# A change to a kernel

A Trainium2 kernel in raw Bass. Each change is traced through the code before it is run; then its result is given, and at the end why.

## The inputs

The reference program's inputs, by name, type and shape:

~~~text
x: float32 [16, 64, 256]
ctx_2048: float32 [16, 64, 256]
mask_BxSxS2_ff0: float32 [16, 64, 64]
g_xattn: float32 [2]
g_ffn: float32 [2]
L0_xattn_Wq: float32 [256, 256]
L0_xattn_bq: float32 [256]
L0_xattn_Wk: float32 [256, 256]
L0_xattn_bk: float32 [256]
L0_xattn_Wv: float32 [256, 256]
L0_xattn_bv: float32 [256]
L0_ffn_w_gate: float32 [1024, 256]
L0_ffn_w_up: float32 [1024, 256]
L0_ffn_w_down: float32 [256, 1024]
L0_ffn_ln_weight: float32 [1024]
L1_xattn_ln_w: float32 [256]
L1_xattn_ln_b: float32 [256]
L1_xattn_wq: float32 [2048, 256]
L1_xattn_wq_scale: float32 []
L1_xattn_q_in_scale: float32 [256]
L1_xattn_wqx: float32 [2048, 256]
L1_xattn_wqx_scale: float32 []
L1_xattn_qx_in_scale: float32 [256]
L1_xattn_wk: float32 [1024, 256]
L1_xattn_wk_scale: float32 []
L1_xattn_k_in_scale: float32 [256]
L1_xattn_wv: float32 [1024, 256]
L1_xattn_wv_scale: float32 []
L1_xattn_v_in_scale: float32 [256]
L1_xattn_w_kv_x: float32 [2048, 256]
L1_xattn_qln_w: float32 [128]
L1_xattn_qln_b: float32 [128]
L1_xattn_kln_w: float32 [128]
L1_xattn_kln_b: float32 [128]
L1_xattn_qxln_w: float32 [128]
L1_xattn_qxln_b: float32 [128]
L1_xattn_kxln_w: float32 [128]
L1_xattn_kxln_b: float32 [128]
L1_xattn_wproj: float32 [256, 4096]
L1_xattn_proj_w_scale: float32 []
L1_xattn_proj_in_scale: float32 []
L1_xattn_proj_smooth: float32 [4096]
L1_ffn_W1: float32 [7, 256, 256]
L1_ffn_Wg: float32 [7, 256, 256]
L1_ffn_W2: float32 [7, 256, 256]
L1_ffn_Ws1: float32 [256, 256]
L1_ffn_Wsg: float32 [256, 256]
L1_ffn_Ws2: float32 [256, 256]
L1_ffn_gate_w: float32 [256, 7]
L1_ffn_gate_b: float32 [7]
L1_ffn_biases: float32 [7]
~~~

## The kernel

This version passes the check below. Parts that the changes do not touch are left out, as marked.

~~~python
from contextlib import ExitStack, contextmanager
import concourse.bass as bass
from concourse import mybir
F32 = mybir.dt.float32
F32R = mybir.dt.float32r
BF16 = mybir.dt.bfloat16
U16 = mybir.dt.uint16
ALU = mybir.AluOpType
ACT = mybir.ActivationFunctionType
AX = mybir.AxisListType
P = 128
BATCH, SEQ, E = 16, 64, 256
TOK = BATCH * SEQ
TILES = TOK // P
KT = E // P
ST = 4
GROUPS = TILES // ST
INNER = 1024
HEADS, KV, D = 16, 8, 128
# ... lines 20 to 38 left out
def flamingo_program(nc, t):
    ctx = ExitStack()
    with ctx:
        def sb(name, shape, dt=F32):
            return ctx.enter_context(nc.sbuf_tensor(name, shape, dt))
        k = {
# ... lines 45 to 51 left out
            "inv": sb("inv", [P, 4 * KT]),
        }
        with ExitStack() as right, ExitStack() as left:
# ... lines 55 to 58 left out
            freed = (2, 3, 5, 6)
            ctx_out = OutputWeights(nc, "x", *([w[i][:].rearrange("p c (h f) -> p (c h) f", f=E) for i in freed] for w in (slots.hi, slots.lo)),
                                    [slots.lo_at[i] for i in freed], HEADS * D, range(4))
            k["kvx"] = nc.dram_tensor("kvx_rows", (TILES, P, 2 * KV * D), F32, kind="Internal").ap()
# ... lines 63 to 68 stand in the diff
    CH = 512
    COUNT = 9
    def __init__(self, nc, c):
        def each(name, n, shape):
            tensors = [c.enter_context(nc.sbuf_tensor(f"{name}{i}", shape, F32R)) for i in range(n)]
            return tensors, [nc.sbuf_base - (n - i) * KT * self.CH * 4 for i in range(n)]
        self.hi, self.hi_at = each("w_hi", self.COUNT, [P, KT, self.CH])
        self.lo, self.lo_at = each("w_lo", self.COUNT, [P, KT, self.CH])
        self.p_hi, self.p_hi_at = each("p_hi", 4, [P, 4, E])
        self.p_lo, self.p_lo_at = each("p_lo", 4, [P, 4, E])
class PassWeights:
    CH = 512
    def __init__(self, nc, c, k, slots, kinds, places, cross):
        self.nc, self.k, self.cross, self.kinds = nc, k, cross, kinds
        L = self.L = "x" if cross else "c"
        def sb(name, shape, dt=F32):
            return c.enter_context(nc.sbuf_tensor(f"{L}_{name}", shape, dt))
# ... lines 86 to 91 left out
    def semaphores(self, take):
        L = self.L
# ... lines 94 to 112 left out
    def load(self, sp, t, n):
        kind, i = self.kinds[n]
        source = {"q": "L1_wqxT" if self.cross else "L1_wqT", "k": "L1_wkT", "v": "L1_wvT"}[kind]
        sp.dma_start(self.raw[n][:], t[source][:, i * self.CH:(i + 1) * self.CH].rearrange("(c p) f -> p c f", p=P)).then_inc(self.loaded[n], 16)
    def scale(self, dve):
        V = self.nc.vector
# ... lines 119 to 122 left out
        V.reciprocal(self.ismooth[:], self.smooth[:]).then_inc(self.scales, 1)
# ... lines 124 to 127 left out
    def mean(self, dve, n):
        V, s = self.nc.vector, self.sums[:, n, :]
        dve.wait_ge(self.loaded[n], 16)
        V.tensor_reduce(s, self.raw[n][:].rearrange("p c (h d) -> p (c h) d", d=D), AX.X, ALU.add).then_inc(self.sum_done, 1)
        dve.wait_ge(self.sum_done, self.centred_count(n))
        V.tensor_scalar(s, s, 1.0 / D, None, ALU.mult).then_inc(self.mean_done, 1)
    def centre(self, pool, n):
        pool.wait_ge(self.mean_done, self.centred_count(n))
        heads = self.raw[n][:].rearrange("p c (h d) -> p (c h) d", d=D)
        self.nc.gpsimd.tensor_tensor(heads, heads, bcast(self.sums[:, n, :], 2, D), ALU.subtract).then_inc(self.centred, 1)
    def high(self, act, n):
# ... lines 139 to 144 left out
        for c_ in range(KT):
            last = self.nc.scalar.activation(self.hi[n][:, c_, :], self.raw[n][:, c_, :], ACT.Copy, scale=self.sc[:, "qkv".index(kind), c_:c_ + 1])
        last.then_inc(self.hi_done, 1)
    def low(self, dve, n, earlier=False):
        if not earlier:
            dve.wait_ge(self.hi_done, n + 1)
        for c_ in range(KT):
            last = self.nc.vector.scalar_tensor_tensor(self.lo[n][:, c_, :], self.raw[n][:, c_, :], self.sc[:, "qkv".index(self.kinds[n][0]), c_:c_ + 1],
                                                       self.hi[n][:, c_, :].bitcast(F32), ALU.mult, ALU.subtract)
        last.then_inc(self.lo_done, 1)
class OutputWeights:
    CH = 512
# ... lines 157 to 162 left out
    def load(self, sp, t, i):
        at = self.first + i * self.CH
        sp.dma_start(self.raw[i][:], t["L1_wprojT"][at:at + self.CH, :].rearrange("(h d) f -> d h f", d=D)).then_inc(self.loaded[i], 16)
    def high(self, act, i):
        act.wait_ge(self.loaded[i], 16)
        self.nc.scalar.activation(self.hi[i], self.raw[i][:], ACT.Copy).then_inc(self.hi_done, 1)
    def low(self, pool, i):
        pool.wait_ge(self.hi_done, self.order.index(i) + 1)
        self.nc.gpsimd.tensor_tensor(self.lo[i], self.raw[i][:], self.hi[i].bitcast(F32), ALU.subtract).then_inc(self.lo_done, 1)
class Experts:
# ... lines 173 to 176 left out
    def __init__(self, nc, c, take, k, slots, qkT_at, banks, outputs):
        self.nc, self.k = nc, k
        def sb(name, shape, dt=F32):
            return c.enter_context(nc.sbuf_tensor("m_" + name, shape, dt))
# ... lines 181 to 190 left out
        self.xn, self.xnT = over("xn", [P, 2, E], xq_at + 8 * KB), over("xnT", [P, 2, KT, P], xq_at + 10 * KB)
# ... lines 192 to 232 left out
    def high(self, act, i):
        e, m = divmod(i, 3)
        act.wait_ge(self.raw_loaded[i % self.RING], 16 * (i // self.RING + 1))
        if e >= self.SETS:
            act.wait_ge(self.q["y_done"], 2 * (self.last_unit(e - self.SETS) + 1))
        self.nc.scalar.activation(self.w_hi[e % self.SETS][m][:], self.raw[i % self.RING][:], ACT.Copy).then_inc(self.q["w_hi_done"], 1)
    def low(self, pool, i):
        e, m = divmod(i, 3)
        pool.wait_ge(self.q["w_hi_done"], i + 1)
        self.nc.gpsimd.tensor_tensor(self.w_lo[e % self.SETS][m][:], self.raw[i % self.RING][:], self.w_hi[e % self.SETS][m][:].bitcast(F32),
                                     ALU.subtract).then_inc(self.q["w_lo_done"], 1)
    def moments(self, dve, j):
        V, q, u = self.nc.vector, self.q, j % 2
# ... lines 246 to 258 left out
    def normalise(self, dve, j):
        u = j % 2
        dve.wait_ge(self.q["rs_done"], j + 1)
        if j >= 2:
            dve.wait_ge(self.q["turned"], j - 1)
        self.nc.vector.tensor_scalar(self.xn[:, u, :], self.k["x"][:, j, :], self.mv[:, u, 0:1], self.rs[:, u:u + 1],
                                     ALU.subtract, ALU.mult).then_inc(self.q["normed"], 1)
    def turn(self, pe, j, bank):
        pe.wait_ge(self.q["normed"], j + 1)
        if j > 0:
            pe.wait_ge(self.q["lg_done"], j)
        for c_ in range(KT):
            last = self.nc.tensor.transpose(bank[:, c_ * P:(c_ + 1) * P], self.xn[:, j % 2, c_ * P:(c_ + 1) * P], self.k["ident"][:])
        last.then_inc(self.q["turned"], 1)
    def keep(self, act, j, bank):
        act.wait_ge(self.q["turned"], j + 1)
# ... lines 275 to 277 left out
        turned = bank[:, 0:E].rearrange("p (c n) -> p c n", c=KT)
        self.nc.scalar.activation(self.xnT[:, j % 2], turned, ACT.Copy).then_inc(self.q["xnT_done"], 1)
        self.nc.scalar.activation(self.xT_hi[:, :, j * P:(j + 1) * P], turned, ACT.Copy).then_inc(self.q["xhi_done"], 1)
    def rest(self, pool, j):
        pool.wait_ge(self.q["xhi_done"], j + 1)
        for c_ in range(KT):
# ... lines 284 to 290 left out
        for c_ in range(KT):
            last = self.nc.tensor.matmul(bank[:, E:E + self.X], self.xnT[:, j % 2, c_, :], self.gw[:, c_, :], start=c_ == 0, stop=c_ == KT - 1)
        last.then_inc(self.q["logits_done"], 1)
    def keep_logits(self, dve, j, bank):
# ... lines 295 to 298 left out
        self.nc.vector.tensor_tensor(self.lg[:, j, :], bank[:, E:E + self.X], self.gb[:], ALU.add).then_inc(self.q["lg_done"], 1)
    def less_max(self, dve, s):
        V, q, r = self.nc.vector, self.q, slice(s * ST, (s + 1) * ST)
        dve.wait_ge(q["lg_done"], (s + 1) * ST)
        V.tensor_reduce(self.mx[:, r], self.lg[:, r, :], AX.X, ALU.max).then_inc(q["mx_done"], 1)
        dve.wait_ge(q["mx_done"], s + 1)
        V.tensor_tensor(self.lg[:, r, :], self.lg[:, r, :], bcast(self.mx[:, r], 2, self.X), ALU.subtract).then_inc(q["sub_done"], 1)
    def exponent(self, act, s):
        r = slice(s * ST, (s + 1) * ST)
        act.wait_ge(self.q["sub_done"], s + 1)
        self.nc.scalar.activation(self.lg[:, r, :], self.lg[:, r, :], ACT.Exp).then_inc(self.q["exp_done"], 1)
    def route(self, dve, s):
        V, q, X, r = self.nc.vector, self.q, self.X, slice(s * ST, (s + 1) * ST)
# ... lines 312 to 315 left out
        V.reciprocal(sm, sm).then_inc(q["rec_done"], 1)
# ... lines 317 to 338 left out
        V.reciprocal(sm, sm).then_inc(q["wr_done"], 1)
# ... lines 340 to 360 left out
        for c_ in range(KT):
# ... lines 362 to 392 left out
    def hidden(self, dve, n, f):
        dve.wait_ge(self.q["silu_done"], n * KT + f + 1)
        dve.wait_ge(self.q["g_done"], n * KT + f + 1)
        if n > 0:
            dve.wait_ge(self.q["hlo_done"], (n - 1) * KT + f + 1)
        self.nc.vector.tensor_tensor(self.h[:, f, :], self.silu[:, f, :], self.first[f][1][:], ALU.mult).then_inc(self.q["h_done"], 1)
# ... lines 399 to 413 left out
class Norms:
    def __init__(self, nc, c, take, k):
        def sb(name, shape):
            return c.enter_context(nc.sbuf_tensor("ln_" + name, shape, F32))
# ... lines 418 to 423 left out
    def moments(self, dve, n, twice=False):
        V, u = self.nc.vector, n % 2
# ... lines 426 to 433 left out
    def apply(self, dve, n, out):
        dve.wait_ge(self.rstd_done, n + 1)
        for j in range(ST):
            self.nc.vector.tensor_scalar(out(j), self.tile(n, j), self.mv[:, n % 2, j, 0:1], self.rstd[:, n % 2, j:j + 1],
                                         ALU.subtract, ALU.mult).then_inc(self.normed, 1)
    def tile(self, n, j):
        return self.k["x"][:, (n % GROUPS) * ST + j, :]
    def on_pool(self, pool, n):
        pool.wait_ge(self.ve_done, n + 1)
        self.nc.gpsimd.tensor_tensor(self.rstd[:, n % 2, :], self.ve[:, n % 2, :], self.k["half"][:, 0:ST], ALU.pow).then_inc(self.rstd_done, 1)
class Ternary:
    def __init__(self, nc, c, take, k, values, raw, wsum):
        def sb(name, shape, dt=F32):
            return c.enter_context(nc.sbuf_tensor("tern_" + name, shape, dt))
        self.nc, self.k, self.values, self.raw, self.wsum = nc, k, values, raw, wsum
        self.colsum, self.mean, self.inverse = sb("colsum", [P, 3]), sb("mean", [P, 3]), sb("inverse", [P, 3])
# ... lines 450 to 457 left out
    def column_sum(self, act, n):
        act.wait_ge(self.loaded[n], 16)
        self.nc.scalar.activation(self.values[n][:], self.raw[n][:], ACT.Abs, accum_out=self.colsum[:, n:n + 1]).then_inc(self.colsum_done, 1)
# ... lines 461 to 463 left out
    def means(self, dve):
        dve.wait_ge(self.wsum_done, 1)
        self.nc.vector.tensor_scalar(self.mean[:], self.wsum[:, 0:3], 1.0 / (E * INNER), QUANT_EPS, ALU.mult, ALU.max).then_inc(self.mean_done, 1)
        dve.wait_ge(self.mean_done, 1)
        self.nc.vector.reciprocal(self.inverse[:], self.mean[:]).then_inc(self.inverse_done, 1)
    def scale(self, act, n):
        act.wait_ge(self.inverse_done, 1)
        self.nc.scalar.activation(self.raw[n][:], self.raw[n][:], ACT.Identity, scale=self.inverse[:, n:n + 1],
                                  bias=self.k["magic"][:, 0:1]).then_inc(self.scaled, 1)
    def clip(self, dve, n):
        V = self.nc.vector
        dve.wait_ge(self.scaled, n + 1)
        V.tensor_scalar(self.values[n][:], self.raw[n][:], MAGIC, 1.0, ALU.subtract, ALU.min).then_inc(self.clipped, 1)
        dve.wait_ge(self.clipped, n + 1)
        V.tensor_scalar(self.values[n][:], self.values[n][:], -1.0, None, ALU.max).then_inc(self.rounded, 1)
def front(nc, t, k, weights, slots):
    with phase_semaphores(nc) as take, ExitStack() as c:
        FC = INNER // P
        N = ST * P
        W = 4 * KT
        UNITS = GROUPS * W
        def sb(name, shape, dt=F32):
            return c.enter_context(nc.sbuf_tensor("f_" + name, shape, dt))
# ... lines 487 to 498 left out
        xn = sb("xn", [P, GROUPS, ST, E])
# ... lines 500 to 508 left out
        lw, lb, ins, inv = sb("lw", [P, KT]), sb("lb", [P, KT]), sb("ins", [P, W]), k["inv"]
# ... lines 510 to 518 left out
        CH, KC = 512, 2 * KV * D // 512
        ctxT = over("ctxT", [P, KT, TOK], slots.p_hi_at[0])
        kept = over("kept", [P, 4, CH], slots.p_hi_at[2])
        w_ctx = over("w_ctx", [P, KC, KT, CH], slots.p_lo_at[0])
        ctx_sums = sb("ctx_sums", [P, 2, 8])
        k["ctxT"], k["w_ctx"] = ctxT, w_ctx
        PRODUCTS = [(tile, chunk) for chunk in (2, 3, 0) for tile in range(TILES)]
        EARLY = 16
        RING = 8
        yb, kb = over("yb", [P, RING, N], at["h"], BF16), over("kb", [P, 2, N], at["h"] + 8 * KB, BF16)
        big = over("big", [P, 2, N], at["h"] + 10 * KB, BF16)
# ... lines 530 to 536 stand in the diff
        HALF = FC // 2
        tq = [bank[2:4], bank[2:4]]
        ln = Norms(nc, c, take, k)
        tern = Ternary(nc, c, take, k, values, raw, bank[7])
        wg, wu = (w[:].rearrange("p (c f) -> p c f", c=KT) for w in tern.values[:2])
        wd = tern.values[2][:].rearrange("p (c f) -> p c f", c=FC)
        names = ("consts_made", "x_loaded0", "x_loaded1", "qk_loaded", "v_loaded", "gate_loaded", "gate_made", "lnw_loaded", "ln_loaded",
                 "turned", "xnT_done", "qk_done", "qk_kept", "v_done", "v_kept", "sc_done", "masked", "max_done", "sub_done",
# ... lines 545 to 548 left out
                 "ins_done", "qturned", "lnT_done", "over_done", "clipped", "power_done", "lift_done", "big_done",
                 "ctx_loaded", "wctx_loaded0", "wctx_loaded1", "wctx_loaded2", "wctx_loaded3", "csum_done", "cmean_done", "ccentred",
                 "ctx_done", "ctx_kept", "stored0", "stored1", "stored2", "stored3")
# ... lines 552 to 557 left out
        weights.semaphores(take)
        block = c.enter_context(nc.Block())
        @block.sync
        def _(sp):
# ... lines 562 to 566 left out
            for dst, src in ((lw, 'L1_ln_w'), (lb, 'L1_ln_b')):
                sp.dma_start(dst[:], t[src]).then_inc(q['ln_loaded'], 16)
# ... lines 569 to 580 left out
            for n, src in enumerate(('L1_q_in_scale', 'L1_k_in_scale', 'L1_v_in_scale', 'L1_qx_in_scale')):
                sp.dma_start(ins[:, n * KT:(n + 1) * KT], t[src]).then_inc(q['ln_loaded'], 16)
            weights.load(sp, t, 3)
            sp.dma_start(w_ctx[:, 1], t['L1_wkvxT'][:, 1 * CH:2 * CH].rearrange('(c p) f -> p c f', p=P)).then_inc(q[f'wctx_loaded{1}'], 16)
            sp.dma_start(w_ctx[:, 2], t['L1_wkvxT'][:, 2 * CH:3 * CH].rearrange('(c p) f -> p c f', p=P)).then_inc(q[f'wctx_loaded{2}'], 16)
            sp.dma_start(w_ctx[:, 0], t['L1_wkvxT'][:, 0 * CH:1 * CH].rearrange('(c p) f -> p c f', p=P)).then_inc(q[f'wctx_loaded{0}'], 16)
            for n in range(4, len(weights.kinds)):
                weights.load(sp, t, n)
            sp.dma_start(ctxT[:], t['ctxT'].rearrange('(c p) n -> p c n', p=P)).then_inc(q['ctx_loaded'], 16)
            sp.dma_start(w_ctx[:, 3], t['L1_wkvxT'][:, 3 * CH:4 * CH].rearrange('(c p) f -> p c f', p=P)).then_inc(q[f'wctx_loaded{3}'], 16)
            sp.dma_start(lnw[:], t['L0_lnw'].rearrange('(o n) -> o n', o=1).broadcast_to([P, INNER])).then_inc(q['lnw_loaded'], 16)
            for e, (tile, chunk) in enumerate(PRODUCTS):
                sp.wait_ge(q['ctx_kept'], e + 1)
                sp.dma_start(k['kvx'][tile, :, chunk * CH:(chunk + 1) * CH], kept[:, e % 4, :]).then_inc(stored[e % 4], 16)
# ... lines 595 to 599 left out
        def _(pool):
            G = nc.gpsimd
            def weigh(s, j):
                pool.wait_ge(q["ssq_done"], s * ST + j + 1)
                G.tensor_tensor(h[:, s, j, :], h[:, s, j, :], lnw[:], ALU.mult).then_inc(q["hw_done"], 1)
            def centre_context(n):
                pool.wait_ge(q["cmean_done"], n + 1)
                heads = w_ctx[:, n].rearrange("p c (h d) -> p (c h) d", d=D)
                G.tensor_tensor(heads, heads, bcast(ctx_sums[:, n, :], 2, D), ALU.subtract).then_inc(q["ccentred"], 1)
            def rms(s):
                pool.wait_ge(q["ms_done"], s + 1)
                G.tensor_tensor(r[:, s, :], ms[:, s, :], k["half"][:, 0:ST], ALU.pow).then_inc(q["r_done"], 1)
            G.memset(k['half'][:], -0.5).then_inc(q['consts_made'], 1)
# ... lines 613 to 637 stand in the diff
            weigh(1, 1)
            weigh(1, 2)
            weigh(1, 3)
            rms(1)
            centre_context(1)
            ln.on_pool(pool, 4)
            ln.on_pool(pool, 5)
        @block.vector
        def _(dve):
# ... lines 647 to 652 left out
            def less_max(s):
# ... lines 654 to 663 left out
            def divide(s):
# ... lines 665 to 669 left out
                V.reciprocal(rc[:, s], sm[:, s]).then_inc(q["rec_done"], 1)
# ... lines 671 to 673 left out
            def add_attention(s):
# ... lines 675 to 681 left out
            def largest(s):
                dve.wait_ge(ln.normed, (GROUPS + s) * ST + ST)
                V.tensor_reduce(am[:, s], xn[:, s], AX.X, ALU.max, apply_absolute_value=True).then_inc(q["am_done"], 1)
            def token_scales(s):
# ... lines 686 to 688 left out
                V.reciprocal(sx[:, s], am[:, s]).then_inc(q["sx_done"], 1)
            def round_tokens(s):
                dve.wait_ge(q["sx_done"], s + 1)
                for j in range(ST):
                    V.tensor_scalar(xn[:, s, j, :], xn[:, s, j, :], sx[:, s, j:j + 1], MAGIC, ALU.mult, ALU.add).then_inc(q["rnd_done"], 1)
            def product_scales(s):
                dve.wait_ge(q["inv_done"], s + 1)
                dve.wait_ge(tern.mean_done, 1)
                V.tensor_scalar(dg[:, s], am[:, s], tern.mean[:, 0:1], None, ALU.mult).then_inc(q["d_done"], 1)
                V.tensor_scalar(du[:, s], am[:, s], tern.mean[:, 1:2], None, ALU.mult).then_inc(q["d_done"], 1)
            def hidden(s, n):
# ... lines 700 to 705 left out
            def hidden_largest(s, j):
                dve.wait_ge(q["hw_done"], s * ST + j + 1)
                V.tensor_reduce(ah[:, s, j:j + 1], h[:, s, j, :], AX.X, ALU.max, apply_absolute_value=True).then_inc(q["ah_done"], 1)
            def mean_square(s):
                dve.wait_ge(q["ssq_done"], s * ST + ST)
                V.tensor_scalar(ms[:, s], ssq[:, s], 1.0 / INNER, RMS_EPS, ALU.mult, ALU.add).then_inc(q["ms_done"], 1)
            def hidden_scales(s):
# ... lines 713 to 718 left out
                V.reciprocal(hinv[:, s], hm[:, s]).then_inc(q["hinv_done"], 1)
                V.tensor_scalar(od[:, s], hm[:, s], tern.mean[:, 2:3], k["gate"][:, 2:3], ALU.mult, ALU.mult).then_inc(q["hinv_done"], 1)
# ... lines 721 to 726 left out
            def add_ffn(s):
                for j in range(ST):
                    tile, i = k["x"][:, s * ST + j, :], s * ST + j
                    dve.wait_ge(q["y_done"], i + 1)
                    V.scalar_tensor_tensor(tile, yp[i % 2][:, 0:E], od[:, s, j:j + 1], tile, ALU.mult, ALU.add).then_inc(q["ffn_done"], 1)
                dve.wait_ge(q["ffn_done"], s * ST + ST)
            def context_mean(n):
                dve.wait_ge(q[f"wctx_loaded{n}"], 16)
                V.tensor_reduce(ctx_sums[:, n, :], w_ctx[:, n].rearrange("p c (h d) -> p (c h) d", d=D), AX.X, ALU.add).then_inc(q["csum_done"], 1)
                dve.wait_ge(q["csum_done"], n + 1)
                V.tensor_scalar(ctx_sums[:, n, :], ctx_sums[:, n, :], 1.0 / D, None, ALU.mult).then_inc(q["cmean_done"], 1)
            def round_two(u0):
# ... lines 739 to 751 left out
                for u in two:
                    s, w = u // W, u % W
                    dve.wait_ge(q["big_done"], u + 1)
# ... lines 755 to 846 stand in the diff
            round_two(2)
            ln.apply(dve, 5, lambda j: qn[:, 1, j, :])
            round_two(4)
        @block.scalar
        def _(act):
            A = nc.scalar
            def keep_tokens(s):
                act.wait_ge(q["turned"], s + 1)
                for c_ in range(KT):
                    A.activation(anT[:, s, c_, :], tp[c_][:], ACT.Copy).then_inc(q["xnT_done"], 1)
            def keep_qk(s, n):
                dst, bias = ((qT, bq), (kT, bk))[n]
                for f in range(KT):
                    act.wait_ge(q["qk_done"], s * 4 + n * 2 + f + 1)
                    A.activation(dst[:, s, f, :], qk[f][:], ACT.Identity, bias=bias[:, f:f + 1]).then_inc(q["qk_kept"], 1)
            def exponent(s):
                act.wait_ge(q["sub_done"], s + 1)
                for b in range(2):
                    rows = slice(b * SEQ, (b + 1) * SEQ)
                    A.activation(probs[rows, s, :, b * SEQ:(b + 1) * SEQ], s_[rows, s], ACT.Exp).then_inc(q["exp_done"], 1)
# ... lines 867 to 869 left out
            def keep_integers(s):
                for c_ in range(KT):
                    act.wait_ge(q["xturned"], s * KT + c_ + 1)
                    if s == 0 and c_ == 0:
                        act.wait_ge(q["o_done"], GROUPS * 2)
                    A.activation(xqT[:, s, c_, :], turned[c_][:], ACT.Identity, bias=k["unmagic"][:, 0:1]).then_inc(q["xqT_done"], 1)
            def gated(s, n):
# ... lines 877 to 882 left out
                A.activation(silu[:, i % 2, :], gp[i % 2][:], ACT.Silu, scale=dg[:, s, n // 2:n // 2 + 1]).then_inc(q["silu_done"], 1)
            def square(s, j):
                i = s * ST + j
                act.wait_ge(q["h_done"], 2 * i + 2)
                if i > 0:
                    act.wait_ge(q["ssq_done"], i)
                A.activation(junk[:], h[:, s, j, :], ACT.Square, accum_out=ssq[:, s, j:j + 1]).then_inc(q["ssq_done"], 1)
            def keep_hidden(s, j):
# ... lines 891 to 897 left out
            def keep_context(e):
                act.wait_ge(q["ctx_done"], e + 1)
                if e >= 4:
                    act.wait_ge(stored[e % 4], 16 * (e // 4))
                A.activation(kept[:, e % 4, :], context_bank(e)[:], ACT.Copy).then_inc(q["ctx_kept"], 1)
            def weigh_tokens(s):
                act.wait_ge(q["ln_loaded"], 96)
                act.wait_ge(q["qturned"], s + 1)
                for c_ in range(KT):
                    A.activation(lnT[s][:, c_, :], tq[s][c_][:], ACT.Identity, bias=lb[:, c_:c_ + 1],
                                 scale=lw[:, c_:c_ + 1]).then_inc(q["lnT_done"], 1)
            def over_scale(u):
                s, w = u // W, u % W
                act.wait_ge(q["ins_done"], 1)
# ... lines 912 to 915 left out
                A.activation(out, lnT[s][:, w % KT, :], ACT.Copy, scale=inv[:, w:w + 1]).then_inc(q["over_done"], 1)
            act.wait_ge(q['consts_made'], 7)
            keep_tokens(0)
# ... lines 919 to 1013 stand in the diff
        def _(pe):
            T = nc.tensor
            def turn(s):
                if s > 0:
                    pe.wait_ge(q["xnT_done"], s * KT)
                for j in range(ST):
                    pe.wait_ge(ln.normed, s * ST + j + 1)
                    for c_ in range(KT):
                        last = T.transpose(tp[c_][:, j * P:(j + 1) * P], an[:, s, j, c_ * P:(c_ + 1) * P], k["ident"][:])
                last.then_inc(q["turned"], 1)
# ... lines 1024 to 1066 left out
            def turn_integers(s):
                pe.wait_ge(q["rnd_done"], s * ST + ST)
                for c_ in range(KT):
# ... lines 1070 to 1073 left out
                    else:
                        pe.wait_ge(tern.mean_done, 1)
# ... lines 1076 to 1078 left out
            def gate_up(s, n):
# ... lines 1080 to 1082 left out
                if i == 0:
                    pe.wait_ge(tern.rounded, 2)
# ... lines 1085 to 1093 left out
            def turn_hidden(s, j):
# ... lines 1095 to 1105 left out
            def down(s, j):
                i = s * ST + j
                pe.wait_ge(q["hT_done"], 2 * i + 2)
                if i == 0:
                    pe.wait_ge(tern.rounded, 3)
# ... lines 1111 to 1116 left out
            def context(e):
# ... lines 1118 to 1121 left out
                if e % TILES == 0:
                    pe.wait_ge(q[f"wctx_loaded{chunk}"], 16)
                    if chunk < 2:
                        pe.wait_ge(q["ccentred"], chunk + 1)
                if e == EARLY:
                    pe.wait_ge(q["h_done"], GROUPS * 2 * ST)
                elif e >= 2:
                    pe.wait_ge(q["ctx_kept"], e - 1)
# ... lines 1130 to 1135 stand in the diff
                for j in range(ST):
                    pe.wait_ge(ln.normed, (2 * GROUPS + s) * ST + j + 1)
                    for c_ in range(KT):
                        last = T.transpose(tq[s][c_][:, j * P:(j + 1) * P], qn[:, s, j, c_ * P:(c_ + 1) * P], k["ident"][:])
                last.then_inc(q["qturned"], 1)
            pe.wait_ge(q['consts_made'], 7)
# ... lines 1142 to 1149 stand in the diff
            attend(0)
            project_qk(1)
            tern.total(pe)
            scores(1)
            project_v(1)
            turn_probs(1)
            turn_integers(0)
# ... lines 1157 to 1187 stand in the diff
            gate_up(1, 7)
# ... lines 1189 to 1199 stand in the diff
            down(0, 2)
            down(0, 3)
            context(19)
# ... lines 1203 to 1219 stand in the diff
            return c.enter_context(nc.sbuf_tensor(f"g_{name}", shape, dt))
        def ps(name):
            return c.enter_context(nc.psum_tensor(f"g_{name}", [P, 512], F32))
        CH = 512
        NN, NV, NP = 6, 2, 4
        NORMS = 4
# ... lines 1226 to 1232 left out
        kraw = [nc.alloc_sbuf_tensor_at(f"g_kraw{i}", [P, CH], F32, offset=xqc_at + (i * 3 + 1) * KT * P * 4) for i in range(2)]
        stats, eps = sb("stats", [P, NORMS, 2, 6]), sb("eps", [P, 1])
        sb("unused", [P, 983])
        ve, rs, qn = sb("ve", [P, NORMS, 4]), sb("rs", [P, NORMS, 4]), sb("qn", [P, 2, CH])
        ex = sb("ex", [P, 2, CH])
        mx, sm, rc = sb("mx", [P, 2, 8]), sb("sm", [P, 2, 8]), sb("rc", [P, 2, 8])
        pT = sb("pT", [P, 2, GH, P])
        yb, kb = (sb(name, [P, 2, 2 * CH], BF16) for name in ("yb", "kb"))
        ksq, kve, krs = sb("ksq", [P, KV, D + 1]), sb("kve", [P, TILES * KV]), sb("krs", [P, TILES * KV])
        cat = sb("cat", [P, 2, 2 * GH, P], F32R)
        late_kept = [pT[:, i].rearrange("p g m -> p (g m)") for i in range(2)]
        late_kept += [nc.alloc_sbuf_tensor_at(f"g_late_kept{i}", [P, CH], F32, offset=nc.sbuf_base - (2 - i) * CH * 4)[:] for i in range(2)]
# ... lines 1245 to 1251 stand in the diff
        UNITS = len(moe.UNITS)
        CHUNKS = (("k", 0), ("q", 0), ("q", 1), ("k", 1), ("q", 2), ("q", 3), ("v", 0), ("v", 1))
        OWN_PLACE = {("q", 0): 0, ("q", 1): 1, ("q", 2): 2, ("q", 3): 3, ("k", 0): 4, ("k", 1): 5, ("v", 0): 6, ("v", 1): 7}
# ... lines 1255 to 1259 left out
        names = ("eps_made", "xqc_done", "qkv_done", "turned", "sc_done", "pt_done", "pv_done", "yh_done", "sq_done", "stats_done", "var_done", "tev_done",
                 "vev_done", "exp_done", "ptev_done", "qn_done", "kn_done", "max_done", "sub_done", "sum_done", "rec_done",
                 "pn_done", "q1_done", "clipped", "abs_done", "k_done", "big_done", "cat_done", "x_done", "ve_done", "rs_done",
                 "ctx_done", "ctx_kept", "stored0", "stored1", "stored2", "stored3", "over_done", "early_clipped", "early_abs", "early_power", "early_big", "early_done", "late_clipped", "late_abs", "late_power", "late_big", "late_done", "k_loaded0", "k_loaded1", "kn_loaded", "ksq_done", "kve_done", "krs_done", "v_loaded0", "v_loaded1", "hi_stored", "lo_stored", "back1", "back2", "back3")
# ... lines 1264 to 1272 left out
        def weights(n):
# ... lines 1274 to 1278 left out
        def bank(n, i):
# ... lines 1280 to 1308 left out
        with nc.Block() as block:
            @block.sync
            def _(sp):
                def norm_keys(n):
                    if n > 0:
                        sp.wait_ge(q["kve_done"], n)
                    sp.dma_start(ksq[:, :, 0:D], k["kvx"][n, :, 0:2 * CH].rearrange("p (h d) -> p h d", d=D)).then_inc(q["kn_loaded"], 16)
# ... lines 1316 to 1320 left out
                for e in range(TILES):
                    sp.wait_ge(q["ctx_kept"], e + 1)
                    sp.dma_start(k["kvx"][e, :, CH:2 * CH], late_kept[e % 4]).then_inc(stored[e % 4], 16)
# ... lines 1324 to 1338 left out
                def values(n):
                    sp.dma_start(v[:, n % 2, :], k["kvx"][n - TILES, :, 2 * CH:4 * CH]).then_inc(v_loaded[n % 2], 16)
                def keys(n, i):
                    sp.dma_start(kraw[i][:], k["kvx"][n - TILES, :, i * CH:(i + 1) * CH]).then_inc(k_loaded[i], 16)
# ... lines 1343 to 1509 left out
            def _(dve):
# ... lines 1511 to 1525 left out
                def scale(n, i):
                    at = measured(n, i)
                    dve.wait_ge(q["rs_done"], at + 1)
                    if n > 0 or i >= 2:
                        dve.wait_ge(q["turned"], n * NN + i - 1)
                    V.tensor_tensor(qn[:, i % 2, :].rearrange("p (h d) -> p h d", d=D), bank(n, i)[:].rearrange("p (h d) -> p h d", d=D),
                                    bcast(rs[:, at % NORMS, :], 2, D), ALU.mult).then_inc(q["qn_done"], 1)
                def less_max(n, h):
# ... lines 1534 to 1541 left out
                def total(n, h):
# ... lines 1543 to 1548 left out
                    V.reciprocal(rc[:, h, :], sm[:, h, :]).then_inc(q["rec_done"], 1)
                def unload(n, h):
# ... lines 1551 to 1553 left out
                    V.tensor_tensor(yb[:, h, :].rearrange("p (b h s) -> p b h s", b=2, s=SEQ),
                                    op[:].rearrange("p b (h s) -> p b h s", s=SEQ),
                                    bcast(bcast(weights(n).ismooth[:, 2 * GH * h:2 * GH * (h + 1)], 1, 2), 3, SEQ), ALU.mult).then_inc(q["q1_done"], 1)
                def clip(n, h):
                    dve.wait_ge(q["q1_done"], n * 2 + h + 1)
                    V.tensor_scalar(yb[:, h, :], yb[:, h, :], FP8_MAX, -FP8_MAX, ALU.min, ALU.max).then_inc(q["clipped"], 1)
# ... lines 1560 to 1590 left out
                def add_x(n):
# ... lines 1592 to 1595 left out
                    V.scalar_tensor_tensor(tile, proj[OUT_BANK][:, 0:E], weights(n).coef[:, 1:2], tile, ALU.mult, ALU.add).then_inc(q["x_done"], 1)
# ... lines 1597 to 1729 left out
                moe.hidden(dve, 4, 0)
                moe.hidden(dve, 4, 1)
                moe.add(dve, 3)
                for n in range(5, UNITS):
                    moe.hidden(dve, n, 0)
                    moe.hidden(dve, n, 1)
# ... lines 1736 to 1738 left out
            def _(act):
                A = nc.scalar
                def add_eps(n, i):
                    at = measured(n, i)
                    act.wait_ge(q["stats_done"], stats_to(n, i))
# ... lines 1744 to 1750 stand in the diff
                def key_squares(n):
                    act.wait_ge(q["kn_loaded"], 16 * (n + 1))
                    A.activation(ksq[:, :, 0:D], ksq[:, :, 0:D], ACT.Square, scale=D ** -0.5).then_inc(q["ksq_done"], 1)
                def scale(n, i):
# ... lines 1755 to 1760 left out
                    else:
                        act.wait_ge(q["rs_done"], measured(n, i) + 1)
                        source, by = bank(n, i), rs[:, measured(n, i) % NORMS, :]
                    if n > 0 or i >= 2:
                        act.wait_ge(q["turned"], n * NN + i - 1)
# ... lines 1766 to 1768 left out
                def keep_qk(n, i):
                    act.wait_ge(q["turned"], n * NN + i + 1)
# ... lines 1771 to 1773 left out
                    A.activation(qkT[:, n % 2, at:at + 4, :], turns[TURN_BANK[i]][:].rearrange("p (h m) -> p h m", h=4), ACT.Identity,
                                 bias=lnp[:, w + 1:w + 2], scale=lnp[:, w:w + 1]).then_inc(q["tev_done"], 1)
                def keep_v(n, i):
                    if not cross(n):
                        act.wait_ge(q["qkv_done"], projected(n, NN + i))
                        A.activation(v[:, n % 2, i * CH:(i + 1) * CH], bank(n, NN + i)[:], ACT.Copy).then_inc(q["vev_done"], 1)
                def exponent(n, h):
                    act.wait_ge(q["sub_done"], n * 2 + h + 1)
                    A.activation(ex[:, h, :], ex[:, h, :], ACT.Exp, scale=D ** -0.5).then_inc(q["exp_done"], 1)
# ... lines 1783 to 1789 left out
                def over_scale(u):
                    view = u // KT
                    A.activation(k["xq"][:, view, u % KT, ST * P:TOK], k["late"][:, u % KT, :], ACT.Copy, scale=k["inv"][:, u:u + 1]).then_inc(q["over_done"], 1)
# ... lines 1793 to 1941 left out
            def _(pe):
                T = nc.tensor
# ... lines 1944 to 1978 left out
                def context(e):
                    if e >= 2:
                        pe.wait_ge(q["ctx_kept"], e - 1)
                    for c_ in range(KT):
                        last = T.matmul(op[:, e % 2], k["ctxT"][:, c_, e * P:(e + 1) * P], k["w_ctx"][:, 1, c_, :], start=c_ == 0, stop=c_ == KT - 1)
                    last.then_inc(q["ctx_done"], 1)
                def turn(n, i):
# ... lines 1986 to 2004 left out
                    last.then_inc(q["turned"], 1)
# ... lines 2006 to 2042 left out
                def output_half(n, h):
# ... lines 2044 to 2055 left out
                    for hd in range(2 * GH * h, 2 * GH * (h + 1)):
                        for part, w in enumerate((out.hi, out.lo)):
                            last = T.matmul(proj[OUT_BANK][:, 0:E], cat[:, h, hd % (2 * GH), :], w[hd // 4][:, hd % 4, :],
                                            start=hd == 0 and part == 0, stop=hd == HEADS - 1 and part == 1)
                    last.then_inc(q["yh_done"], 1)
                def output(n):
# ... lines 2062 to 2071 stand in the diff
                    context(3)
                    project(n, 3)
                    context(4)
                    project(n, 4)
                    turn(n, 1)
                    context(5)
                    turn(n, 2)
                    context(6)
                    context(7)
                    project(n, 5)
                    turn(n, 3)
                    project(n, 6)
                    turn(n, 4)
# ... lines 2085 to 2181 left out
def kernel(**a):
# ... lines 2183 to 2189 left out
    def turned(name):
        return np.ascontiguousarray(np.asarray(a[name]).T)
    ins = {
# ... lines 2193 to 2221 left out
~~~

## The check

Each version is built for the chip and then run in the instruction-level simulator with its race detector on. The run must end, and the outputs must be finite and agree with the reference within bounds. A version can fail by a data race, a semaphore race, a deadlock, NaN or inf, wrong values, a read of memory that it has not written, or a refusal by the build. The simulator fills memory that was never written with NaN and refuses most reads of bytes that still belong to an earlier tile.

## Change 1, to the kernel above

~~~diff
--- before.py
+++ after.py
@@ -63,6 +63,7 @@
             k["wx"] = nc.dram_tensor("wx_parts", (3, 2, P, KT, Slots.CH), F32, kind="Internal").ap()
             k["xq"] = right.enter_context(nc.sbuf_tensor("xq_all", [P, 4, KT, TOK], BF16, side="right"))
             k["xq_at"] = nc.sbuf_top
+            k["op"] = right.enter_context(nc.psum_tensor("g_op", [P, 2, 512], F32))
             front(nc, t, k, own, slots)
             grouped_attention(nc, t, k, slots, own, ctx, own_out, ctx_out)
 class Slots:
@@ -530,7 +531,7 @@
         k["late"] = over("lnT1", [P, KT, N], at["room"] + 832)
         lnT = [over("lnT0", [P, KT, N], at["xqT"]), k["late"]]
         qn = xn
-        bank = [c.enter_context(nc.psum_tensor(f"f_bank{i}", [P, 512], F32)) for i in range(8)]
+        bank = [c.enter_context(nc.psum_tensor(f"f_bank{i}", [P, 512], F32)) for i in range(6)] + [k["op"][:, 0], k["op"][:, 1]]
         tp, qk, vo, scores_at = bank[0:2], bank[2:4], bank[4:6], bank[6]
         gp, up, yp = bank[2:4], bank[4:6], bank[0:2]
         turned = bank[6:8]
@@ -613,25 +614,25 @@
             G.memset(k['ident'][:], 0.0).then_inc(q['consts_made'], 1)
             pool.wait_ge(q['consts_made'], 2)
             G.affine_select(out=k['ident'][:], in_=k['ident'][:], compare_op=ALU.not_equal, fill=1.0, base=0, pattern=[[-1, P]], channel_multiplier=1).then_inc(q['consts_made'], 1)
+            ln.on_pool(pool, 0)
             G.memset(k['ones'][:], 1.0).then_inc(q['consts_made'], 1)
             G.memset(k['magic'][:], MAGIC).then_inc(q['consts_made'], 1)
             G.memset(probs[:], 0.0).then_inc(q['consts_made'], 1)
             G.memset(k['unmagic'][:], -MAGIC).then_inc(q['consts_made'], 1)
-            ln.on_pool(pool, 0)
             weights.centre(pool, 0)
             weights.centre(pool, 1)
+            ln.on_pool(pool, 1)
             weights.centre(pool, 2)
-            ln.on_pool(pool, 1)
             ln.on_pool(pool, 2)
+            weights.centre(pool, 3)
+            centre_context(0)
             ln.on_pool(pool, 3)
-            weights.centre(pool, 3)
             pool.wait_ge(q['lnw_loaded'], 16)
             weigh(0, 0)
             weigh(0, 1)
-            centre_context(0)
             weigh(0, 2)
+            weigh(0, 3)
             weights.centre(pool, 4)
-            weigh(0, 3)
             weigh(1, 0)
             weights.centre(pool, 5)
             rms(0)
@@ -755,92 +756,92 @@
                     V.tensor_tensor(k["xq"][:, w // KT, w % KT, s * N:(s + 1) * N], big[:, u % 2, :], kb[:, u % 2, :], ALU.subtract)
             dve.wait_ge(x_loaded[0], 16)
             ln.moments(dve, 0)
+            weights.mean(dve, 0)
             ln.apply(dve, 0, lambda j: an[:, 0, j, :])
-            weights.mean(dve, 0)
             weights.mean(dve, 1)
-            weights.mean(dve, 2)
             dve.wait_ge(x_loaded[1], 16)
             ln.moments(dve, 1)
             ln.apply(dve, 1, lambda j: an[:, 1, j, :])
             dve.wait_ge(q['v_loaded'], 48)
             less_max(0)
+            weights.mean(dve, 2)
             keep_values(0)
             divide(0)
+            add_attention(0)
+            ln.moments(dve, 2)
             dve.wait_ge(q['gate_made'], 1)
             weights.scale(dve)
-            add_attention(0)
-            ln.moments(dve, 2)
+            ln.apply(dve, 2, lambda j: xn[:, 0, j, :])
             weights.mean(dve, 3)
-            ln.apply(dve, 2, lambda j: xn[:, 0, j, :])
             largest(0)
+            tern.means(dve)
             context_mean(0)
             token_scales(0)
-            tern.means(dve)
+            less_max(1)
+            tern.clip(dve, 0)
             round_tokens(0)
-            less_max(1)
             keep_values(1)
             divide(1)
+            add_attention(1)
+            tern.clip(dve, 1)
+            product_scales(0)
+            ln.moments(dve, 3)
             weights.low(dve, 0)
-            add_attention(1)
-            product_scales(0)
-            tern.clip(dve, 0)
-            tern.clip(dve, 1)
-            ln.moments(dve, 3)
+            ln.apply(dve, 3, lambda j: xn[:, 1, j, :])
             hidden(0, 0)
-            ln.apply(dve, 3, lambda j: xn[:, 1, j, :])
+            largest(1)
             hidden(0, 1)
-            largest(1)
-            weights.mean(dve, 4)
-            hidden(0, 2)
-            hidden(0, 3)
             token_scales(1)
             round_tokens(1)
+            hidden(0, 2)
+            product_scales(1)
+            hidden(0, 3)
+            weights.mean(dve, 4)
             hidden(0, 4)
-            product_scales(1)
+            weights.low(dve, 1)
             hidden(0, 5)
-            weights.mean(dve, 5)
+            context_mean(1)
             hidden(0, 6)
             hidden_largest(0, 0)
+            hidden(0, 7)
             tern.clip(dve, 2)
-            hidden(0, 7)
             hidden(1, 0)
-            weights.low(dve, 1)
-            context_mean(1)
+            hidden_largest(0, 1)
             hidden(1, 1)
             mean_square(0)
-            hidden_largest(0, 1)
             hidden(1, 2)
+            weights.mean(dve, 5)
+            hidden(1, 3)
             hidden_largest(0, 2)
-            hidden(1, 3)
-            weights.low(dve, 2)
             hidden(1, 4)
             hidden_largest(0, 3)
+            weights.low(dve, 2)
+            hidden(1, 5)
+            hidden(1, 6)
+            hidden_scales(0)
             weights.low(dve, 3)
-            hidden_scales(0)
-            hidden(1, 5)
             round_hidden(0, 0)
-            hidden(1, 6)
+            weights.low(dve, 4)
             round_hidden(0, 1)
-            weights.low(dve, 4)
             hidden(1, 7)
+            dve.wait_ge(q['ln_loaded'], 96)
+            V.reciprocal(inv[:], ins[:]).then_inc(q['ins_done'], 1)
             hidden_largest(1, 0)
+            mean_square(1)
+            hidden_largest(1, 1)
+            hidden_largest(1, 2)
             round_hidden(0, 2)
-            hidden_largest(1, 1)
-            mean_square(1)
-            hidden_largest(1, 2)
             round_hidden(0, 3)
             hidden_largest(1, 3)
             hidden_scales(1)
+            add_ffn(0)
             round_hidden(1, 0)
-            add_ffn(0)
             ln.moments(dve, 4, twice=True)
             round_hidden(1, 1)
+            ln.apply(dve, 4, lambda j: qn[:, 0, j, :])
             round_hidden(1, 2)
-            ln.apply(dve, 4, lambda j: qn[:, 0, j, :])
             round_hidden(1, 3)
             weights.low(dve, 5)
-            dve.wait_ge(q['ln_loaded'], 96)
-            V.reciprocal(inv[:], ins[:]).then_inc(q['ins_done'], 1)
             round_two(0)
             add_ffn(1)
             ln.moments(dve, 5, twice=True)
@@ -919,95 +920,95 @@
             act.wait_ge(q['qk_loaded'], 64)
             keep_qk(0, 0)
             keep_qk(0, 1)
+            keep_tokens(1)
             tern.column_sum(act, 0)
-            keep_tokens(1)
             exponent(0)
             keep_probs(0)
             act.wait_ge(q['gate_loaded'], 32)
             A.activation(k['gate'][:], gate_raw[:], ACT.Tanh).then_inc(q['gate_made'], 1)
             tern.column_sum(act, 1)
+            tern.column_sum(act, 2)
+            keep_qk(1, 0)
+            keep_qk(1, 1)
+            tern.scale(act, 0)
+            exponent(1)
             weights.high(act, 0)
-            keep_qk(1, 0)
-            tern.column_sum(act, 2)
-            keep_qk(1, 1)
-            exponent(1)
+            weights.high(act, 1)
             keep_probs(1)
-            tern.scale(act, 0)
-            weights.high(act, 1)
+            tern.scale(act, 1)
+            keep_integers(0)
+            tern.scale(act, 2)
             keep_context(0)
-            tern.scale(act, 1)
             keep_context(1)
-            keep_integers(0)
+            gated(0, 0)
             keep_context(2)
+            gated(0, 1)
             keep_context(3)
-            weights.high(act, 2)
-            gated(0, 0)
-            tern.scale(act, 2)
-            gated(0, 1)
-            keep_context(4)
             gated(0, 2)
             square(0, 0)
-            keep_context(5)
             gated(0, 3)
-            square(0, 1)
+            weights.high(act, 2)
+            keep_context(4)
             gated(0, 4)
             gated(0, 5)
+            keep_context(5)
+            square(0, 1)
             gated(0, 6)
             keep_context(6)
+            square(0, 2)
             keep_integers(1)
             gated(0, 7)
             keep_context(7)
             gated(1, 0)
-            weights.high(act, 3)
-            square(0, 2)
-            gated(1, 1)
             square(0, 3)
             keep_context(8)
+            keep_context(9)
+            gated(1, 1)
             gated(1, 2)
             square(1, 0)
-            keep_context(9)
             gated(1, 3)
+            keep_context(10)
             gated(1, 4)
-            keep_context(10)
             square(1, 1)
+            keep_context(11)
             gated(1, 5)
-            keep_context(11)
             keep_context(12)
             gated(1, 6)
+            weights.high(act, 3)
+            gated(1, 7)
+            keep_context(13)
             weights.high(act, 4)
             weights.high(act, 5)
-            keep_context(13)
-            gated(1, 7)
             square(1, 2)
+            keep_hidden(0, 0)
             keep_context(14)
             square(1, 3)
             keep_context(15)
+            keep_hidden(0, 1)
             keep_context(EARLY)
-            keep_hidden(0, 0)
             keep_context(17)
-            keep_hidden(0, 1)
+            weights.high(act, 6)
+            keep_context(18)
             keep_hidden(0, 2)
-            keep_context(18)
             keep_hidden(0, 3)
-            weights.high(act, 6)
             weights.high(act, 7)
+            keep_hidden(1, 0)
             keep_context(19)
-            keep_hidden(1, 0)
+            keep_context(20)
             keep_hidden(1, 1)
             weigh_tokens(0)
             over_scale(0)
             over_scale(1)
-            keep_context(20)
+            over_scale(2)
             keep_hidden(1, 2)
             keep_hidden(1, 3)
             keep_context(21)
-            over_scale(2)
             over_scale(3)
             over_scale(4)
             over_scale(5)
             keep_context(22)
+            over_scale(6)
             keep_context(23)
-            over_scale(6)
             over_scale(7)
             weigh_tokens(1)
         @block.tensor
@@ -1130,6 +1131,10 @@
                 for c_ in range(KT):
                     last = T.matmul(context_bank(e)[:], ctxT[:, c_, tile * P:(tile + 1) * P], w_ctx[:, chunk, c_, :], start=c_ == 0, stop=c_ == KT - 1)
                 last.then_inc(q["ctx_done"], 1)
+            def context_left(e):
+                pe.wait_ge(q["ccentred"], 2)
+                for c_ in range(KT):
+                    T.matmul(turned[e][:], ctxT[:, c_, e * P:(e + 1) * P], w_ctx[:, 1, c_, :], start=c_ == 0, stop=c_ == KT - 1)
             def turn_normed(s):
                 if s > 0:
                     pe.wait_ge(q["lnT_done"], s * KT)
@@ -1142,8 +1147,8 @@
             turn(0)
             pe.wait_ge(q['qk_loaded'], 64)
             project_qk(0)
+            turn(1)
             scores(0)
-            turn(1)
             pe.wait_ge(q['v_loaded'], 48)
             project_v(0)
             turn_probs(0)
@@ -1157,31 +1162,31 @@
             attend(1)
             context(0)
             context(1)
+            gate_up(0, 0)
             context(2)
             context(3)
-            gate_up(0, 0)
             gate_up(0, 1)
             context(4)
+            gate_up(0, 2)
+            gate_up(0, 3)
             context(5)
-            gate_up(0, 2)
+            gate_up(0, 4)
+            turn_integers(1)
+            gate_up(0, 5)
             context(6)
-            gate_up(0, 3)
-            gate_up(0, 4)
-            gate_up(0, 5)
-            turn_integers(1)
             gate_up(0, 6)
             context(7)
             gate_up(0, 7)
+            context(8)
             gate_up(1, 0)
-            context(8)
+            context(9)
             gate_up(1, 1)
-            context(9)
             gate_up(1, 2)
+            context(10)
             gate_up(1, 3)
-            context(10)
+            context(11)
             gate_up(1, 4)
             gate_up(1, 5)
-            context(11)
             context(12)
             gate_up(1, 6)
             context(13)
@@ -1189,11 +1194,11 @@
             context(14)
             context(15)
             turn_hidden(0, 0)
+            turn_hidden(0, 1)
             context(EARLY)
             context(17)
-            turn_hidden(0, 1)
+            context(18)
             down(0, 0)
-            context(18)
             turn_hidden(0, 2)
             down(0, 1)
             turn_hidden(0, 3)
@@ -1203,17 +1208,19 @@
             turn_hidden(1, 0)
             context(20)
             turn_hidden(1, 1)
+            turn_normed(0)
             down(1, 0)
-            turn_normed(0)
             turn_hidden(1, 2)
+            context(21)
             down(1, 1)
-            context(21)
-            context(22)
             turn_hidden(1, 3)
             down(1, 2)
             down(1, 3)
+            context(22)
             context(23)
+            context_left(0)
             turn_normed(1)
+            context_left(1)
 def grouped_attention(nc, t, k, slots, own, ctx, own_out, ctx_out):
     with phase_semaphores(nc) as take, ExitStack() as c:
         def sb(name, shape, dt=F32):
@@ -1245,7 +1252,7 @@
         proj = [ps("proj0"), ps("proj1"), ps("proj2")]
         turns = [ps("turn0"), ps("turn1")]
         sp_ = ps("scores")
-        op = c.enter_context(nc.psum_tensor("g_op", [P, 2, CH], F32))
+        op = k["op"]
         moe = Experts(nc, c, take, k, slots, qkT_at, [[proj[0], proj[1]], [sp_, turns[1]]], [op[:, 0], op[:, 1]])
         MATRIX = {TILES + 1 + i: i for i in range(6)}
         TOKENS = {TILES + 2 + j: j for j in range(5)}
@@ -1744,7 +1751,8 @@
                     A.activation(ve[:, at % NORMS, :].rearrange("p (a b) -> p a b", b=2), stats[:, at % NORMS, :, 2::3], ACT.Identity,
                                  bias=eps[:], scale=1.0 / D).then_inc(q["var_done"], 1)
                 def keep_context(e):
-                    act.wait_ge(q["ctx_done"], e + 1)
+                    if e >= 2:
+                        act.wait_ge(q["ctx_done"], e - 1)
                     if e >= 4:
                         act.wait_ge(stored[e % 4], 16)
                     A.activation(late_kept[e % 4], op[:, e % 2], ACT.Copy).then_inc(q["ctx_kept"], 1)
@@ -2062,10 +2070,8 @@
                     output_half(n, 0)
                     output_half(n, 1)
                 def ahead(n):
-                    context(0)
                     project(n, 0)
                     project(n, 1)
-                    context(1)
                     context(2)
                     project(n, 2)
                     turn(n, 0)
~~~

### Trace

1. Hunks in order.
- `k["op"]`: `psum_tensor("g_op", [P, 2, 512])` is now made in `right`, before `front`.
- `bank`: six tensors plus `k["op"][:, 0]` and `[:, 1]` as banks 6 and 7, hence `turned`, `scores_at`, `bank[7]` for `tern`.
- Pool, vector and scalar lists of `front`: reordered only (`on_pool`, `centre`, `centre_context`, `weigh`; `mean`, `low`, `tern.*`, `inv`; `keep_*`, `high`, `over_scale`).
- PE: new `context_left(e)`, writing `turned[e]`, waiting `ccentred` 2, no increment. PE list reordered, with `context_left(0)` and `(1)` around `turn_normed(1)`.
- `grouped_attention`: `op = k["op"]`; `keep_context(e)` waits `ctx_done` e-1 from e=2; `ahead` loses `context(0)` and `context(1)`.

2. PSUM space. The Trainium skill gives 8 banks of 2 KiB per partition. `[P, 2, 512]` F32 is 4096 bytes, two banks; `front` adds 6, total 8. Grouped has `proj` 3, `turns` 2, `scores` 1, plus `op` 2, again 8. `g_op` is made once, as the second allocation is removed. Each half of `op` is a whole bank, so a `start` matmul in one half cannot clear bits of the other. Slicing an access pattern again, as `turned[c_][:]` does, is ordinary. Space closes.

3. Does `context_left` read made operands? `w_ctx[:, 1]` is loaded (`wctx_loaded1`), averaged by `context_mean(1)`, centred by Pool `centre_context(1)`. Pool centres 0 then 1, so `pe.wait_ge(q["ccentred"], 2)` means both are complete. `ctxT` was needed by 24 earlier products on this queue. Shapes: [128,128] by [128,512] into [128,512], F32, c_ = 0 then 1 with start and stop. This matches the removed grouped `context(0)` and `context(1)`: same columns `e * P`, same chunk 1, same destinations `op[:, 0]`, `op[:, 1]`.

4. Are banks 6 and 7 free then? `turned` is read last by `keep_integers` and, on the evidence of its name, perhaps `keep_hidden`; the body is left out. PE runs `down(1, 3)` first: i = 7, `pe.wait_ge(q["hT_done"], 16)`, so all 16 hidden copies are complete. `scores_at` and `wsum` readers are far earlier; `turn_integers` carries `wait_ge(tern.mean_done, 1)` for bank 7. `turn_normed(1)` goes to `tq` = banks 2 and 3. `context_bank` is left out; late products appear to use a bank released by `h_done`, while `turned` is still in use by `turn_hidden(1, x)`, so they should not be there. No conflicting reader shows.

5. Who orders `context_left(1)` with the later ACT read? It is PE's last instruction and has no increment. The read is in the next Block, `keep_context(0)` and `(1)` with no wait. The semaphores themselves change at the phase boundary, so ordering likely comes from that boundary, such as the end of the Block. The printed code relies on that boundary for an uncounted engine write already: `round_two(4)` ends with `V.tensor_tensor(k["xq"]...)` without `then_inc`, and the next phase uses `xq`. Whether the boundary drains PE is the one thing the printed lines do not state; a boundary that orders the Vector write but not the PE write would be odd. Small residual risk.

6. Grouped counts. PE now makes contexts 2 to 7, so `ctx_done` ends at 6. `keep_context(2)` waits 1, `(3)` waits 2, `(7)` waits 6: exact. `context(2)` waits `ctx_kept` 1, so bank `op[:, 0]` was read; `context(3)` waits 2; `context(7)` waits 6. Stores still take `ctx_kept` 1 to 8. A hidden waiter for `ctx_done` 8 would hang; none is printed. `project` before `context(2)` uses `proj`, not `op`.

7. Start of `front`. Does the earlier `on_pool(0)` read `half` unwritten? `pool.wait_ge(q['consts_made'], 2)` covers the `half` memset. It waits `ve_done` 1 before the remaining constants, while ACT and PE wait `consts_made` 7; DVE starts with `x_loaded[0]`, `moments(0)`, with no printed wait on constants, so no cycle. Pool `centre(0)`, `centre(1)`, `on_pool(1)` against DVE `mean(0)`, `apply(0)`, `mean(1)`, `moments(1)`, `apply(1)`: each step is fed. `centre(2)` then needs `mean(2)`, after `less_max(0)`, which needs `scores(0)`, after `turn(1)`, which needs `apply(1)`: done. `turn(1)` waits `xnT_done` 2, so `tp` is free.

8. Ternary part. ACT issues three `column_sum`, then `keep_qk(1, *)`, then `scale(0)`, which waits `inverse_done`. PE runs `project_qk(1)`, `tern.total`, then `scores(1)`; DVE runs `means` before `less_max(1)`. `clip(0)` waits `scaled` 1, issued before `exponent(1)`; `clip(1)` follows `add_attention(1)`, ACT `scale(1)` follows `keep_probs(1)`. `high(0)`, `high(1)` need early centres and `weights.scale`. No cycle.

9. Middle. PE `context(e)` needs `ctx_kept` e-1. context(5) needs keep 3, which follows `gated(0, 1)`; gate_up(0,4) precedes `turn_integers(1)`, which needs `round_tokens(1)`, placed before `hidden(0, 2)`. context(7) needs keep 5, after `gated(0, 5)`: gate_up(0,5) is earlier on PE. context(9) needs keep 7, before `gated(1, 0)`. context(13) needs keep 11, before `gated(1, 5)`. Squares: square(0,2) needs `h_done` 6, with `hidden(0, 5)` depending only on gated(0,5). `mean_square(0)` needs `ssq_done` 4, square(0,3) being before `gated(1, 1)`. Pool weighs 0,3 before `centre(4)`; high(4) comes after gated(1,7). `low(2)` needs high(2), `low(3)` high(3) after gated(1,6), `low(4)` high(4) after keep 13: each is reached without later DVE work.

10. Tail. EARLY waits `h_done` 16; `hidden(1, 7)` follows `low(4)` and two roundings, none needing EARLY. ACT's `square(1, 3)` needs the same. context(17) waits `ctx_kept` 16 before `down(0, 0)`, so banks used by the first sixteen are free. `add_ffn(0)` precedes `round_hidden(1, 0)`; down(0,3) precedes turn_hidden(1,0), so it closes. `turn_normed(0)` before `down(1, 0)` needs `apply(4)`, after Pool's `rms(1)` and `centre_context(1)`; the latter needs only an early mean. ACT keep 20 precedes `keep_hidden(1, 1)`; context(20) precedes that turn. context(22) needs keep 20, context(23) keep 21, after `keep_hidden(1, 3)`, whose turn is earlier. The new `ccentred` wait depends on nothing PE still owes.

11. Moved data. `inv` still waits `ln_loaded` 96, six loads of 16. `over_scale(2)` earlier uses slot 2 of the 8-slot `yb`; group 0 of `h` is consumed by then. Mean, low and high sequences keep ascending n, so their counts hold. Whether ternary buffers alias weight slots is left out; `low(1)` now precedes `clip(2)`, unresolved.

12. Forecast: a pass. The riskiest new access is ACT's unwaited read of `op` after `context_left(1)`, which the Block boundary must order; the bank's reuse itself is closed by `pe.wait_ge(q["hT_done"], 2 * i + 2)`. Next risks are a race at that boundary or an unseen alias.

Verdict before the run: it passes the check (chance of passing: 80 in 100).

### Result

The version passed the check.

## Why change 1 passed

A near version read memory that it had not written, or went out of bounds:

~~~text
RuntimeError: Attempt to read data for psum tensor g_op (id: 15) accessed memory that's potentially conflicting with
  - f_bank6 (line 533, 
~~~

From that version to this one:

~~~diff
--- before.py
+++ after.py
@@ -64,4 +64,5 @@
             k["xq"] = right.enter_context(nc.sbuf_tensor("xq_all", [P, 4, KT, TOK], BF16, side="right"))
             k["xq_at"] = nc.sbuf_top
+            k["op"] = right.enter_context(nc.psum_tensor("g_op", [P, 2, 512], F32))
             front(nc, t, k, own, slots)
             grouped_attention(nc, t, k, slots, own, ctx, own_out, ctx_out)
@@ -531,5 +532,5 @@
         lnT = [over("lnT0", [P, KT, N], at["xqT"]), k["late"]]
         qn = xn
-        bank = [c.enter_context(nc.psum_tensor(f"f_bank{i}", [P, 512], F32)) for i in range(8)]
+        bank = [c.enter_context(nc.psum_tensor(f"f_bank{i}", [P, 512], F32)) for i in range(6)] + [k["op"][:, 0], k["op"][:, 1]]
         tp, qk, vo, scores_at = bank[0:2], bank[2:4], bank[4:6], bank[6]
         gp, up, yp = bank[2:4], bank[4:6], bank[0:2]
@@ -1252,5 +1253,5 @@
         turns = [ps("turn0"), ps("turn1")]
         sp_ = ps("scores")
-        op = c.enter_context(nc.psum_tensor("g_op", [P, 2, CH], F32))
+        op = k["op"]
         moe = Experts(nc, c, take, k, slots, qkT_at, [[proj[0], proj[1]], [sp_, turns[1]]], [op[:, 0], op[:, 1]])
         MATRIX = {TILES + 1 + i: i for i in range(6)}
~~~

The riskiest spot is the data that crosses from one phase to the next in PSUM. `context_left(0)` and `context_left(1)` fill banks at the end of `front`, and the next phase's `keep_context(0)` and `keep_context(1)` read `op[:, e % 2]` with no matmul of their own phase before them.

In the near version the matmuls wrote `turned[e]`, which were the tensors `f_bank6` and `f_bank7`, while the read named a separate later tensor `g_op`. The message says so: the read for `g_op` touched memory "potentially conflicting with - f_bank6". The rule, from the message, is that the simulator refuses most reads through one tensor of bytes last written under another. Any agreement of addresses does not help.

Here `k["op"]` is allocated once in `right`, before `front`; `bank` ends in `[k["op"][:, 0], k["op"][:, 1]]`, and `op = k["op"]`. Writer and reader are one tensor that outlives both phases. Space stays at 6 + 2 banks in `front` and 3 + 2 + 1 + 2 in the next phase.

Within `front` the banks look free by then, since `down(1, 3)` waits `hT_done` 16; the bodies of `keep_hidden` and `context_bank` are not printed. Across the phases the order most likely comes from the Block's end, which the run accepts; no printed line shows it.

The trace in hindsight. The forecast was right. Step 2 saw that `g_op` is made once, but used it only for space and bank separation; no step said that the shared name is what makes the cross-phase read legal, which is the near version's fault. Step 5 asked about the order of that read and left it open; the pass settles it for the checker, not for the chip. Steps 6 and 10 recount correctly: `ctx_done` ends at 6, `keep_context(7)` waits 6, `ctx_kept` still reaches 8. Steps 4 and 11 rested on left-out lines (`keep_hidden`, `context_bank`, ternary aliases), and step 5 on a guess about the boundary; the pass shows no fault there.

To carry over. When a result is left in PSUM for a later phase, check that the writer and the reader use the same tensor, allocated in a scope that spans both phases, and that something orders the write before the read.
